# A change to a kernel

A Trainium2 kernel in raw Bass. Each change is traced through the code before it is run; then its result is given, and at the end why.

## The inputs

From the reference program:

~~~python
kernel_name = 'mk_seq_preln_d1_jaxref_r8_4b14d4'
_drawn_inputs = setup_inputs
def setup_inputs(seed: int=0):
    np.random.seed(seed)
    _w = jnp.asarray
    def _L0_attn_setup():
        import jax, jax.numpy as jnp
        import numpy as np
        HEADS = 16
        def _fm(t):
            return jax.nn.elu(t) + 1.0
        key = jax.random.key(seed)
        ks = jax.random.split(key, 9)
        B, N, D = (4, 1024, 128)
        s = 1.0 / np.sqrt(D)
        return {'x': jax.random.normal(ks[0], (B, N, D), dtype=jnp.float32), 'wq': jax.random.normal(ks[1], (D, D), dtype=jnp.float32) * s, 'bq': jnp.zeros((D,), dtype=jnp.float32), 'wk': jax.random.normal(ks[2], (D, D), dtype=jnp.float32) * s, 'bk': jnp.zeros((D,), dtype=jnp.float32), 'wv': jax.random.normal(ks[3], (D, D), dtype=jnp.float32) * s, 'bv': jnp.zeros((D,), dtype=jnp.float32), 'wo': jax.random.normal(ks[4], (D, D), dtype=jnp.float32) * s, 'bo': jnp.zeros((D,), dtype=jnp.float32)}
    _L0_attn_in = _L0_attn_setup()
    def _L0_ffn_setup():
        import jax, jax.numpy as jnp
        import numpy as np
        B, S, D, E, F = (2, 256, 128, 8, 512)
        key = jax.random.key(seed)
        ks = jax.random.split(key, 4)
        return {'hidden_states': jax.random.normal(ks[0], (B, S, D), dtype=jnp.float32), 'Wr': jax.random.normal(ks[1], (D, E), dtype=jnp.float32) * (1.0 / np.sqrt(D)), 'W1': jax.random.normal(ks[2], (E, D, F), dtype=jnp.float32) * (1.0 / np.sqrt(D)), 'b1': jnp.zeros((E, F), dtype=jnp.float32), 'W2': jax.random.normal(ks[3], (E, F, D), dtype=jnp.float32) * (1.0 / np.sqrt(F)), 'b2': jnp.zeros((E, D), dtype=jnp.float32)}
    _L0_ffn_in = _L0_ffn_setup()
    _d = {'L0_attn_x': _L0_attn_in['x'], 'L0_attn_wq': _L0_attn_in['wq'], 'L0_attn_bq': _L0_attn_in['bq'], 'L0_attn_wk': _L0_attn_in['wk'], 'L0_attn_bk': _L0_attn_in['bk'], 'L0_attn_wv': _L0_attn_in['wv'], 'L0_attn_bv': _L0_attn_in['bv'], 'L0_attn_wo': _L0_attn_in['wo'], 'L0_attn_bo': _L0_attn_in['bo'], 'L0_ffn_Wr': _L0_ffn_in['Wr'], 'L0_ffn_W1': _L0_ffn_in['W1'], 'L0_ffn_b1': _L0_ffn_in['b1'], 'L0_ffn_W2': _L0_ffn_in['W2'], 'L0_ffn_b2': _L0_ffn_in['b2']}
    _x0 = _d['L0_attn_x']
    _d['L0_attn_x'] = jax.random.normal(jax.random.fold_in(jax.random.key(seed), 1), (4, 512, 128), dtype=_x0.dtype)
    del _x0
    return _d
def setup_inputs(seed=0):
    import zlib
    import numpy as np
    out = dict(_drawn_inputs(seed))
    spreads = {'L0_attn_bq': (0.0, 2.0),
     'L0_attn_bk': (0.0, 2.0),
     'L0_attn_bv': (0.0, 0.1),
     'L0_attn_bo': (0.0, 0.1),
     'L0_ffn_b1': (0.0, 0.314),
     'L0_ffn_b2': (0.0, 0.1)}
    factors = {}
    for name, (base, spread) in spreads.items():
        noise = np.random.default_rng([zlib.crc32(name.encode()), seed]).standard_normal(out[name].shape)
        drawn = base * np.exp(spread * noise) if base else spread * noise
        out[name] = jnp.asarray(drawn.astype(out[name].dtype))
    for name, factor in factors.items():
        out[name] = (out[name] * factor).astype(out[name].dtype)
    return out
~~~

## The kernel

This version passes the check below.

~~~python
from contextlib import ExitStack
import concourse.bass as bass
from concourse import mybir
F32 = mybir.dt.float32
F16 = mybir.dt.float16
BF16 = mybir.dt.bfloat16
I32 = mybir.dt.int32
U32 = mybir.dt.uint32
ALU = mybir.AluOpType
ACT = mybir.ActivationFunctionType
AX_X = mybir.AxisListType.X
P = 128
HEADS = 16
LN_EPS = 1e-5
DEN_EPS = 1e-6
WARM_START = 14
WARM_ROUTING = 42
WARM_FIRST = 4
WARM_LAST = (3, 6, 10, 1, 3, 5)
VEC = 2
def preln_linear_attention_moe(nc, x, wq, bq, wk, bk, wv, bv, wo, bo, Wr, W1, b1, W2, b2, out):
    B, N, D = x.shape
    E, _, F = W1.shape
    assert D == P and N % P == 0 and F % P == 0
    J = N // P
    T = B * J
    TOK = B * N
    HD = D // HEADS
    FC = F // P
    SLOT_TILES = T + E - 1
    RING = 4
    W1_RING = 3
    SHIFT = 7
    PROB, NUMBER = D, D + 1
    TAIL = D + 4
    ROW = D + TAIL
    REGION = TOK + P
    NV = D + 1
    ND = D + HEADS
    CNT = J * E
    SKIP = 2 * TOK
    assert P == 1 << SHIFT
    with ExitStack() as ctx:
        def sb(name, shape, dt=F32):
            return ctx.enter_context(nc.sbuf_tensor(name, shape, dt))
        def ps(name, shape, dt=F32):
            return ctx.enter_context(nc.psum_tensor(name, shape, dt))
        def sem(name):
            return ctx.enter_context(nc.semaphore(name))
        rows_dram = nc.dram_tensor("routed_rows", [(E + 1) * REGION, ROW], F32, kind="Internal").ap()
        x_sb = sb("x_sb", [P, T, D])
        wq_sb = sb("wq_sb", [P, D])
        wkv_sb = sb("wkv_sb", [P, 2 * D])
        wo_sb = sb("wo_sb", [P, D])
        wr_sb = sb("wr_sb", [P, E])
        w1_sb = sb("w1_sb", [P, E, F])
        w2_sb = [sb(f"w2_sb{c}", [P, E, D]) for c in range(FC)]
        b1_rows = sb("b1_rows", [E * FC, P])
        b1_sb = sb("b1_sb", [P, E * FC])
        b2_sb = sb("b2_sb", [P, E * D])
        bias_in = sb("bias_in", [P, 4 * D])
        bias_b = sb("bias_b", [P, 4 * D])
        bias_hi = sb("bias_hi", [P, 4 * D], BF16)
        bias_rest = sb("bias_rest", [P, 4 * D])
        bias_mid = sb("bias_mid", [P, 4 * D], BF16)
        part_mask = sb("part_mask", [P, 1])
        part_step = sb("part_step", [P, 2])
        bias_rows = sb("bias_rows", [P, 4 * D], BF16)
        ident = sb("ident", [P, P])
        head_mask = sb("head_mask", [P, D])
        head_sel = sb("head_sel", [P, HEADS])
        before = sb("before", [P, P], F16)
        ones16 = sb("ones16", [P, P], F16)
        ones_bf = sb("ones_bf", [P, N], BF16)
        region = sb("region", [P, J, E])
        tile_row0 = sb("tile_row0", [P, SLOT_TILES])
        tile_no = sb("tile_no", [P, SLOT_TILES, E - 1])
        ones_e = sb("ones_e", [P, E])
        pad_rows = sb("pad_rows", [P, ROW])
        minus_half = sb("minus_half", [P, J])
        st1 = sb("st1", [P, T, 6])
        mv1 = sb("mv1", [P, T, 2])
        ve1 = sb("ve1", [P, T])
        nm1 = sb("nm1", [P, T])
        rs1 = sb("rs1", [P, T])
        nmr1 = sb("nmr1", [P, T])
        xn = sb("xn", [P, T, D])
        xnT = sb("xnT", [P, T, D])
        e_q = sb("e_q", [P, 2, N])
        qT = sb("qT", [P, B, N])
        e_k = sb("e_k", [P, 2 * J, D])
        k_sb = sb("k_sb", [P, T, D])
        v_sb = sb("v_sb", [P, T, NV])
        kvd = sb("kvd", [P, B, ND])
        den = sb("den", [P, T, HEADS])
        zed = sb("zed", [P, T, HEADS])
        sc = sb("sc", [P, T, D])
        scT = sb("scT", [P, T, D])
        st2 = sb("st2", [P, T, 6])
        mv2 = sb("mv2", [P, T, 2])
        ve2 = sb("ve2", [P, T])
        nm2 = sb("nm2", [P, T])
        rs2 = sb("rs2", [P, T])
        rows = sb("rows", [P, T, ROW])
        hT = sb("hT", [P, T, D])
        lmax = sb("lmax", [P, T])
        lm = sb("lm", [P, T, E])
        pick = sb("pick", [P, T, E])
        first = sb("first", [P, T])
        onehot = sb("onehot", [P, T, E], F16)
        total = sb("total", [P, B, E], F16)
        ex = sb("ex", [P, T, E])
        exsum = sb("exsum", [P, T])
        rk_m = sb("rk_m", [P, T, E])
        rank = sb("rank", [P, T])
        slot_at = sb("slot_at", [P, T], I32)
        count_up = sb("count_up", [P, E], I32)
        tiles_e = sb("tiles_e", [P, E], I32)
        tiles_incl = sb("tiles_incl", [P, E])
        past = sb("past", [P, SLOT_TILES, E - 1])
        tile_expert = sb("tile_expert", [P, SLOT_TILES + 1], I32)
        step_e = sb("step_e", [P, 2, E - 1])
        stepped = sb("stepped", [P, 2, SLOT_TILES, E - 1])
        stepped_n = sb("stepped_n", [P, 2, SLOT_TILES])
        start_own = sb("start_own", [P, SLOT_TILES])
        last_first = sb("last_first", [P, 1])
        tile_start = sb("tile_start", [P, SLOT_TILES + 1], I32)
        again = sb("again", [P, SLOT_TILES])
        skip_row = sb("skip_row", [P, SLOT_TILES], I32)
        part_no = sb("part_no", [P, 1])
        slot = sb("slot", [P, SLOT_TILES, ROW])
        tT = sb("tT", [P, RING, P])
        w1_st = sb("w1_st", [P, W1_RING, F])
        hid = sb("hid", [P, 2, FC, P])
        yb = sb("yb", [P, 2, D])
        pair23 = ps("bank23", [P, 2, 512])
        pair56 = ps("bank56", [P, 2, 512])
        bank = {i: ps(f"bank{i}", [P, 512]) for i in (0, 1, 4, 7)}
        bank |= {2: pair23[:, 0], 3: pair23[:, 1], 5: pair56[:, 0], 6: pair56[:, 1]}
        xnT_ps = bank[0]
        att_ps = bank[1]
        q_ps = bank[1]
        kv_ps = pair23[:].rearrange("p a (j c) -> p (a j) c", j=2)
        ks_ps = bank[4]
        hT_ps = bank[4]
        nd_ps = pair56[:].rearrange("p a (j c) -> p (a j) c", j=2)
        scT_ps = bank[7]
        lg_ps = bank[7][:, 0:J * E]
        rk_ps = bank[0][:, 0:J * E]
        b1_ps = bank[5]
        cnt_ps = bank[0]
        warm_ps = bank[2]
        tT_ps = [bank[0], bank[4]]
        hid_ps = [bank[2], bank[3]]
        y_ps = [bank[5], bank[6]]
        x_in = [sem(f"x_in{b}") for b in range(B)]
        wq_in, wkv_in, bias_in_s, wo_in, wr_in = sem("wq_in"), sem("wkv_in"), sem("bias_in_s"), sem("wo_in"), sem("wr_in")
        b1_in, b2_in, w1_in, w2_in = sem("b1_in"), sem("b2_in"), sem("w1_in"), sem("w2_in")
        pool_set, pool_const = sem("pool_set"), sem("pool_const")
        masks_s, xnv_s, dve_const, bias_ch, bias_done = sem("masks_s"), sem("xnv_s"), sem("dve_const"), sem("bias_ch"), sem("bias_done")
        st1_s, mv1_s, ve1_s, rs1_s, nmr1_s, xn_s = sem("st1_s"), sem("mv1_s"), sem("ve1_s"), sem("rs1_s"), sem("nmr1_s"), sem("xn_s")
        xnT_mm, xnT_s = sem("xnT_mm"), sem("xnT_s")
        q_mm, eq_s, q_s = sem("q_mm"), sem("eq_s"), sem("q_s")
        kv_mm, ek_s, k_s, v_s = sem("kv_mm"), sem("ek_s"), sem("k_s"), sem("v_s")
        ks_mm, kvd_s = sem("ks_mm"), sem("kvd_s")
        nd_mm, den_s, zed_s, sc_s = sem("nd_mm"), sem("den_s"), sem("zed_s"), sem("sc_s")
        scT_mm, scT_s = sem("scT_mm"), sem("scT_s")
        att_mm, x1_s = sem("att_mm"), sem("x1_s")
        st2_s, mv2_s, ve2_s, rs2_s, h_s = sem("st2_s"), sem("mv2_s"), sem("ve2_s"), sem("rs2_s"), sem("h_s")
        hT_mm, hT_s = sem("hT_mm"), sem("hT_s")
        lg_mm, lmax_s, lm_s, pick_s, first_s, onehot_s, total_s = (sem("lg_mm"), sem("lmax_s"), sem("lm_s"), sem("pick_s"),
                                                                  sem("first_s"), sem("onehot_s"), sem("total_s"))
        ex_s, exsum_s, prob_s = sem("ex_s"), sem("exsum_s"), sem("prob_s")
        rk_mm, rkm_s, rank_s, slot_at_s, number_s = sem("rk_mm"), sem("rkm_s"), sem("rank_s"), sem("slot_at_s"), sem("number_s")
        rows_out, pads_out = sem("rows_out"), sem("pads_out")
        cnt_mm, route_ch, tile_expert_s, tile_start_s = (sem("cnt_mm"), sem("route_ch"), sem("tile_expert_s"),
                                                         sem("tile_start_s"))
        b1_mm, b1_s = sem("b1_mm"), sem("b1_s")
        slot_in = [sem(f"slot_in{i}") for i in range(SLOT_TILES)]
        y_out = sem("y_out")
        tT_mm, tT_s, w1_s = sem("tT_mm"), sem("tT_s"), sem("w1_s")
        hid_mm, hid_s, y_mm, yb_s, y_s = sem("hid_mm"), sem("hid_s"), sem("y_mm"), sem("yb_s"), sem("y_s")
        block = ctx.enter_context(nc.Block())
        x_v = x.rearrange("b (p j) d -> b p j d", j=J)
        out_flat = out.rearrange("b n d -> (b n) d")
        def tiles(b):
            return slice(b * J, (b + 1) * J)
        def tile_values(engine, table, top):
            return nc.values_load_multi_w_load_instructions(
                table[0:1, 0:SLOT_TILES], engines=[engine], min_val=0, max_val=top,
                skip_runtime_bounds_check_because="sums of counts of tokens and tiles, which the shapes bound")[1]
        @block.sync
        def _(sp):
            sp.dma_start(x_sb[:, tiles(0), :], x_v[0]).then_inc(x_in[0], 16)
            sp.dma_start(x_sb[:, tiles(1), :], x_v[1]).then_inc(x_in[1], 16)
            for i, bias in enumerate((bq, bk, bv, bo)):
                sp.dma_start(bias_in[:, i * D:(i + 1) * D], bias.partition_broadcast(P)).then_inc(bias_in_s, 16)
            for b in range(2, B):
                sp.dma_start(x_sb[:, tiles(b), :], x_v[b]).then_inc(x_in[b], 16)
            sp.dma_start(wo_sb[:], wo).then_inc(wo_in, 16)
            sp.dma_start(wr_sb[:], Wr).then_inc(wr_in, 16)
            sp.dma_start(b1_rows[:], b1.rearrange("e (c p) -> (e c) p", p=P)).then_inc(b1_in, 16)
            for h in range(2):
                es = slice(h * E // 2, (h + 1) * E // 2)
                sp.dma_start(w1_sb[:, es, :], W1[es].rearrange("e d f -> d e f")).then_inc(w1_in, 16)
            for c in range(FC):
                sp.dma_start(w2_sb[c][:], W2[:, c * P:(c + 1) * P, :].rearrange("e p d -> p e d")).then_inc(w2_in, 16)
            sp.dma_start(b2_sb[:], b2.rearrange("e d -> (e d)").partition_broadcast(P)).then_inc(b2_in, 16)
            sp.wait_ge(number_s, 2)
            sp.dma_start(rows_dram.rearrange("(r n) c -> r n c", n=REGION)[0:E, REGION - P:, :].rearrange("r p c -> p r c"),
                         pad_rows[:].unsqueeze(1).broadcast_to([P, E, ROW])).then_inc(pads_out, 16)
            sp.wait_ge(tile_start_s, 1)
            at = tile_values(mybir.EngineType.SP, tile_start, (E + 1) * REGION - P)
            sp.wait_ge(pads_out, 16)
            sp.wait_ge(rows_out, 16 * T)
            for i in range(SLOT_TILES):
                sp.dma_start(slot[:, i, :], rows_dram[bass.ds(at[i], P), :]).then_inc(slot_in[i], 16)
            sp.wait_ge(y_out, 16 * SLOT_TILES)
        @block.gpsimd
        def _(pool):
            n = [0]
            def cleared(ins):
                n[0] += 1
                ins.then_inc(pool_set, 1)
                pool.wait_ge(pool_set, n[0])
            def select(t, pattern, cm, op, fill, base=0):
                return pool.affine_select(out=t, in_=t, compare_op=op, fill=fill, base=base, pattern=pattern,
                                          channel_multiplier=cm)
            cleared(pool.memset(ident[:], 0.0))
            select(ident[:], [[-1, P]], 1, ALU.not_equal, 1.0).then_inc(pool_const, 1)
            pool.memset(minus_half[:], -0.5).then_inc(pool_const, 1)
            cleared(pool.memset(part_mask[:], 1.0))
            select(part_mask[:], [[0, 1]], -1, ALU.is_ge, 0.0, base=2).then_inc(masks_s, 1)
            cleared(pool.memset(part_step[:], -1.0))
            select(part_step[:], [[-1, 2]], 1, ALU.is_ge, 0.0, base=-1).then_inc(masks_s, 1)
            def ln_scale(b, mv_s, mv, ve_s, ve, nm, rs_s, rs):
                pool.wait_ge(mv_s, J * (b + 1))
                pool.tensor_scalar(ve[:, tiles(b)], mv[:, tiles(b), 1], LN_EPS, None, ALU.add).then_inc(ve_s, 1)
                pool.tensor_scalar(nm[:, tiles(b)], mv[:, tiles(b), 0], -1.0, None, ALU.mult).then_inc(ve_s, 1)
                pool.wait_ge(ve_s, 2 * (b + 1))
                pool.tensor_tensor(rs[:, tiles(b)], ve[:, tiles(b)], minus_half[:], ALU.pow).then_inc(rs_s, 1)
                pool.wait_ge(rs_s, b + 1)
            def ln1(b):
                ln_scale(b, mv1_s, mv1, ve1_s, ve1, nm1, rs1_s, rs1)
                pool.tensor_tensor(nmr1[:, tiles(b)], nm1[:, tiles(b)], rs1[:, tiles(b)], ALU.mult).then_inc(nmr1_s, 1)
            def ln2(b):
                if b == B - 1:
                    pool.wait_ge(ve2_s, 2 * (b + 1))
                    pool.tensor_tensor(rs2[:, tiles(b)], ve2[:, tiles(b)], minus_half[:], ALU.pow).then_inc(rs2_s, 1)
                    return
                ln_scale(b, mv2_s, mv2, ve2_s, ve2, nm2, rs2_s, rs2)
                for t in range(b * J, (b + 1) * J):
                    pool.tensor_scalar(rows[:, t, 0:D], rows[:, t, D:2 * D], nm2[:, t:t + 1], rs2[:, t:t + 1],
                                       ALU.add, ALU.mult).then_inc(h_s, 1)
            def scatter_rows(b):
                pool.wait_ge(slot_at_s, b + 1)
                pool.wait_ge(prob_s, b + 1)
                pool.wait_ge(h_s, J * (b + 1))
                for t in range(b * J, (b + 1) * J):
                    pool.indirect_dma_start(
                        out=rows_dram, out_offset=bass.IndirectOffsetOnAxis(ap=slot_at[:, t:t + 1].bitcast(U32), axis=0),
                        in_=rows[:, t, :], in_offset=None, bounds_check=(E + 1) * REGION - 1, oob_is_err=False)\
                        .then_inc(rows_out, 16)
            def scatter_output(i):
                pool.wait_ge(y_s, i + 1)
                pool.indirect_dma_start(
                    out=out_flat,
                    out_offset=bass.IndirectOffsetOnAxis(ap=slot[:, i, D + NUMBER:D + NUMBER + 1].bitcast(U32), axis=0),
                    in_=slot[:, i, D:2 * D], in_offset=None, bounds_check=TOK - 1, oob_is_err=False)\
                    .then_inc(y_out, 16)
            ln1(0)
            cleared(pool.memset(head_mask[:], 1.0))
            hm = head_mask[:].rearrange("p (h e) -> p h e", e=HD)
            cleared(select(hm, [[-HD, HEADS], [0, HD]], 1, ALU.is_ge, 0.0))
            cleared(select(hm, [[HD, HEADS], [0, HD]], -1, ALU.is_ge, 0.0, base=HD - 1))
            cleared(pool.memset(head_sel[:], 1.0))
            cleared(select(head_sel[:], [[-HD, HEADS]], 1, ALU.is_ge, 0.0))
            select(head_sel[:], [[HD, HEADS]], -1, ALU.is_ge, 0.0, base=HD - 1).then_inc(pool_const, 1)
            ln1(1)
            cleared(pool.memset(before[:], 1.0))
            select(before[:], [[1, P]], -1, ALU.is_gt, 0.0).then_inc(pool_const, 1)
            pool.iota(region[:], pattern=[[0, J], [-1, E]], base=E, channel_multiplier=0,
                      allow_small_or_imprecise_dtypes=True).then_inc(pool_const, 1)
            ln1(2)
            ln1(3)
            pool.wait_ge(dve_const, 6)
            pool.iota(rows[:, :, D + NUMBER].bitcast(I32), pattern=[[N, B], [1, J]], base=0, channel_multiplier=J)\
                .then_inc(number_s, 1)
            pool.iota(pad_rows[:, D + NUMBER:D + NUMBER + 1].bitcast(I32), pattern=[[0, 1]], base=SKIP,
                      channel_multiplier=0).then_inc(number_s, 1)
            pool.iota(tile_row0[:], pattern=[[P, SLOT_TILES]], base=E * REGION, channel_multiplier=0,
                      allow_small_or_imprecise_dtypes=True).then_inc(pool_const, 1)
            pool.iota(part_no[:], pattern=[[0, 1]], base=0, channel_multiplier=1,
                      allow_small_or_imprecise_dtypes=True).then_inc(pool_const, 1)
            pool.iota(tile_no[:], pattern=[[1, SLOT_TILES], [0, E - 1]], base=0, channel_multiplier=0,
                      allow_small_or_imprecise_dtypes=True).then_inc(pool_const, 1)
            pool.wait_ge(number_s, 1)
            ln2(0)
            ln2(1)
            scatter_rows(0)
            ln2(2)
            scatter_rows(1)
            ln2(3)
            scatter_rows(2)
            scatter_rows(3)
            for i in range(SLOT_TILES):
                scatter_output(i)
        @block.scalar
        def _(act):
            act.dma_start(wq_sb[:], wq).then_inc(wq_in, 16)
            act.dma_start(wkv_sb[:, 0:D], wk).then_inc(wkv_in, 16)
            act.dma_start(wkv_sb[:, D:2 * D], wv).then_inc(wkv_in, 16)
            act.preload_act_table(ACT.Exp)
            def normalise(b):
                act.wait_ge(x_in[b], 16)
                act.wait_ge(nmr1_s, b + 1)
                for t in range(b * J, (b + 1) * J - (VEC if b == 0 else 0)):
                    act.activation(xn[:, t, :], x_sb[:, t, :], ACT.Identity, bias=nmr1[:, t:t + 1],
                                   scale=rs1[:, t:t + 1]).then_inc(xn_s, 1)
            def copy_xnT(b):
                act.wait_ge(xnT_mm, b + 1)
                act.copy(xnT[:, tiles(b), :], xnT_ps[:].rearrange("p (j d) -> p j d", j=J)).then_inc(xnT_s, 1)
            def exp_q(b):
                act.wait_ge(q_mm, b + 1)
                act.activation(e_q[:, b % 2, :], q_ps[:], ACT.Exp, bias=-1.0).then_inc(eq_s, 1)
            def exp_k_copy_v(b):
                for h in range(2):
                    act.wait_ge(kv_mm, 2 * b + h + 1)
                    ts = slice(b * J + 2 * h, b * J + 2 * h + 2)
                    kv = kv_ps[:, 2 * h:2 * h + 2, :]
                    es = slice(b % 2 * J + 2 * h, b % 2 * J + 2 * h + 2)
                    act.activation(e_k[:, es, :], kv[:, :, 0:D], ACT.Exp, bias=-1.0).then_inc(ek_s, 1)
                    act.copy(v_sb[:, ts, 0:D], kv[:, :, D:2 * D]).then_inc(v_s, 1)
            def copy_scT(b):
                act.wait_ge(scT_mm, b + 1)
                act.copy(scT[:, tiles(b), :], scT_ps[:].rearrange("p (j d) -> p j d", j=J)).then_inc(scT_s, 1)
            def copy_hT(b):
                act.wait_ge(hT_mm, b + 1)
                act.copy(hT[:, tiles(b), :], hT_ps[:].rearrange("p (j d) -> p j d", j=J)).then_inc(hT_s, 1)
            def exp_logits(b):
                act.wait_ge(lm_s, b + 1)
                act.activation(ex[:, tiles(b), :], lm[:, tiles(b), :], ACT.Exp).then_inc(ex_s, 1)
            normalise(0)
            for s in range(B + 2):
                if s < B:
                    copy_xnT(s)
                    if s + 1 < B:
                        normalise(s + 1)
                if 3 <= s <= B:
                    exp_logits(s - 3)
                if s < B:
                    exp_q(s)
                    exp_k_copy_v(s)
                if 1 <= s <= B:
                    copy_scT(s - 1)
                if s >= 2:
                    copy_hT(s - 2)
                if s == B:
                    exp_logits(s - 2)
            exp_logits(B - 1)
            act.wait_ge(b1_mm, 1)
            act.copy(b1_sb[:], b1_ps[:, 0:E * FC]).then_inc(b1_s, 1)
            act.preload_act_table(ACT.Gelu)
            act.wait_ge(tile_expert_s, 1)
            expert = tile_values(mybir.EngineType.Activation, tile_expert, E - 1)
            def copy_tT(i):
                act.wait_ge(tT_mm, i + 1)
                act.copy(tT[:, i % RING, :], tT_ps[i % 2][:, 0:P]).then_inc(tT_s, 1)
            def gelu(i):
                act.wait_ge(hid_mm, i + 1)
                for c in range(FC):
                    act.activation(hid[:, i % 2, c, :], hid_ps[i % 2][:, c * P:(c + 1) * P], ACT.Gelu,
                                   bias=b1_sb[:, bass.ds(expert[i] * FC + c, 1)]).then_inc(hid_s, 1)
            copy_tT(0)
            copy_tT(1)
            gelu(0)
            for i in range(SLOT_TILES):
                if i + 2 < SLOT_TILES:
                    copy_tT(i + 2)
                if i + 1 < SLOT_TILES:
                    gelu(i + 1)
        @block.vector
        def _(dve):
            dve.memset(ones_bf[:], 1.0).then_inc(dve_const, 1)
            dve.memset(ones16[:], 1.0).then_inc(dve_const, 1)
            dve.memset(ones_e[:], 1.0).then_inc(dve_const, 1)
            dve.memset(v_sb[:, :, D:NV], 1.0).then_inc(dve_const, 1)
            dve.memset(rows[:, :, 2 * D:ROW], 0.0).then_inc(dve_const, 1)
            dve.memset(pad_rows[:], 0.0).then_inc(dve_const, 1)
            def moments(t0, src, st_s, st, mv_s, mv):
                for t in range(t0, t0 + J):
                    dve.bn_stats(st[:, t, :], src[:, t, :]).then_inc(st_s, 1)
                for t in range(t0, t0 + J):
                    dve.wait_ge(st_s, t + 1)
                    dve.bn_aggr(mv[:, t, :], st[:, t, :]).then_inc(mv_s, 1)
            def moments1(b):
                dve.wait_ge(x_in[b], 16)
                moments(b * J, x_sb, st1_s, st1, mv1_s, mv1)
            def bias_parts():
                c = [0]
                def step(ins):
                    c[0] += 1
                    ins.then_inc(bias_ch, 1)
                    dve.wait_ge(bias_ch, c[0])
                dve.wait_ge(bias_in_s, 64)
                dve.wait_ge(masks_s, 2)
                dve.tensor_scalar(bias_b[:, 2 * D:], bias_in[:, 2 * D:], part_mask[:], None, ALU.mult)\
                    .then_inc(bias_ch, 1)
                c[0] += 1
                step(dve.tensor_scalar(bias_b[:, 0:2 * D], bias_in[:, 0:2 * D], 1.0, part_mask[:], ALU.add, ALU.mult))
                step(dve.tensor_copy(bias_hi[:], bias_b[:]))
                step(dve.scalar_tensor_tensor(out=bias_rest[:], in0=bias_hi[:], scalar=part_step[:, 0:1],
                                              in1=bias_b[:], op0=ALU.mult, op1=ALU.add))
                step(dve.tensor_copy(bias_mid[:], bias_rest[:]))
                dve.scalar_tensor_tensor(out=bias_rows[:], in0=bias_mid[:], scalar=part_step[:, 1:2],
                                         in1=bias_rest[:], op0=ALU.mult, op1=ALU.add).then_inc(bias_done, 1)
            def feature_q(b):
                dve.wait_ge(eq_s, b + 1)
                dve.scalar_tensor_tensor(out=qT[:, b, :], in0=e_q[:, b % 2, :], scalar=1.0, in1=q_ps[:], op0=ALU.min,
                                         op1=ALU.max).then_inc(q_s, 1)
            def feature_k(b):
                for h in range(2):
                    ts = slice(b * J + 2 * h, b * J + 2 * h + 2)
                    es = slice(b % 2 * J + 2 * h, b % 2 * J + 2 * h + 2)
                    kv = kv_ps[:, 2 * h:2 * h + 2, :]
                    dve.wait_ge(v_s, 2 * b + h + 1)
                    dve.scalar_tensor_tensor(out=k_sb[:, ts, :], in0=e_k[:, es, :], scalar=1.0, in1=kv[:, :, 0:D],
                                             op0=ALU.min, op1=ALU.max).then_inc(k_s, 1)
            def head_blocks(b):
                dve.wait_ge(ks_mm, b + 1)
                if b == 0:
                    dve.wait_ge(pool_const, 3)
                dve.tensor_tensor(kvd[:, b, 0:D], ks_ps[:, 0:D], head_mask[:], ALU.mult).then_inc(kvd_s, 1)
                dve.tensor_scalar(kvd[:, b, D:ND], head_sel[:], ks_ps[:, D:NV], None, ALU.mult).then_inc(kvd_s, 1)
            def attend(b):
                dve.wait_ge(nd_mm, b + 1)
                dve.tensor_scalar(den[:, tiles(b), :], nd_ps[:, :, D:ND], DEN_EPS, None, ALU.add).then_inc(den_s, 1)
                dve.wait_ge(den_s, b + 1)
                dve.reciprocal(zed[:, tiles(b), :], den[:, tiles(b), :]).then_inc(zed_s, 1)
                dve.wait_ge(zed_s, b + 1)
                dve.tensor_tensor(sc[:, tiles(b), :].rearrange("p j (h e) -> p j h e", e=HD),
                                  nd_ps[:, :, 0:D].rearrange("p j (h e) -> p j h e", e=HD),
                                  zed[:, tiles(b), :].unsqueeze(3).broadcast_to([P, J, HEADS, HD]), ALU.mult)\
                    .then_inc(sc_s, 1)
            def residual(b):
                dve.wait_ge(att_mm, b + 1)
                dve.tensor_tensor(rows[:, tiles(b), D:2 * D], att_ps[:].rearrange("p (j d) -> p j d", j=J),
                                  x_sb[:, tiles(b), :], ALU.add).then_inc(x1_s, 1)
                dve.wait_ge(x1_s, b + 1)
                moments(b * J, rows[:, :, D:2 * D], st2_s, st2, mv2_s, mv2)
            def last_scales(b):
                dve.wait_ge(mv2_s, J * (b + 1))
                dve.tensor_scalar(ve2[:, tiles(b)], mv2[:, tiles(b), 1], LN_EPS, None, ALU.add).then_inc(ve2_s, 1)
                dve.tensor_scalar(nm2[:, tiles(b)], mv2[:, tiles(b), 0], -1.0, None, ALU.mult).then_inc(ve2_s, 1)
            def last_rows(b):
                dve.wait_ge(ve2_s, 2 * (b + 1))
                dve.wait_ge(rs2_s, b + 1)
                for t in range(b * J, (b + 1) * J):
                    dve.tensor_scalar(rows[:, t, 0:D], rows[:, t, D:2 * D], nm2[:, t:t + 1], rs2[:, t:t + 1],
                                      ALU.add, ALU.mult).then_inc(h_s, 1)
            def route(b):
                ts = tiles(b)
                lg = lg_ps.rearrange("p (j e) -> p j e", j=J)
                dve.wait_ge(lg_mm, b + 1)
                dve.tensor_reduce(lmax[:, ts], lg, AX_X, ALU.max).then_inc(lmax_s, 1)
                dve.wait_ge(lmax_s, b + 1)
                dve.tensor_tensor(lm[:, ts, :], lg, lmax[:, ts].unsqueeze(2).broadcast_to([P, J, E]), ALU.subtract)\
                    .then_inc(lm_s, 1)
                dve.wait_ge(lm_s, b + 1)
                if b == 0:
                    dve.wait_ge(pool_const, 5)
                dve.scalar_tensor_tensor(out=pick[:, ts, :], in0=lm[:, ts, :], scalar=0.0, in1=region[:],
                                         op0=ALU.is_equal, op1=ALU.mult).then_inc(pick_s, 1)
                dve.wait_ge(pick_s, b + 1)
                dve.tensor_reduce(first[:, ts], pick[:, ts, :], AX_X, ALU.max).then_inc(first_s, 1)
                dve.wait_ge(first_s, b + 1)
                dve.tensor_tensor(onehot[:, ts, :], region[:], first[:, ts].unsqueeze(2).broadcast_to([P, J, E]),
                                  ALU.is_equal).then_inc(onehot_s, 1)
                dve.wait_ge(onehot_s, b + 1)
                with nc.allow_low_precision(reason="counts up to the tiles of a batch"):
                    dve.tensor_reduce(total[:, b, :], onehot[:, ts, :].rearrange("p j e -> p e j"), AX_X, ALU.add)\
                        .then_inc(total_s, 1)
            def top_probability(b):
                dve.wait_ge(ex_s, b + 1)
                dve.tensor_reduce(exsum[:, tiles(b)], ex[:, tiles(b), :], AX_X, ALU.add).then_inc(exsum_s, 1)
                dve.wait_ge(exsum_s, b + 1)
                dve.reciprocal(rows[:, tiles(b), 2 * D], exsum[:, tiles(b)]).then_inc(prob_s, 1)
            def slots(b):
                ts = tiles(b)
                if b < B - 1:
                    dve.wait_ge(rk_mm, b + 1)
                dve.tensor_tensor(rk_m[:, ts, :], rk_ps.rearrange("p (j e) -> p j e", j=J),
                                  onehot[:, ts, :], ALU.mult).then_inc(rkm_s, 1)
                dve.wait_ge(rkm_s, b + 1)
                dve.tensor_reduce(rank[:, ts], rk_m[:, ts, :], AX_X, ALU.add).then_inc(rank_s, 1)
                dve.wait_ge(rank_s, b + 1)
                dve.scalar_tensor_tensor(out=slot_at[:, ts], in0=first[:, ts], scalar=float(REGION), in1=rank[:, ts],
                                         op0=ALU.mult, op1=ALU.add).then_inc(slot_at_s, 1)
            moments1(0)
            moments1(1)
            dve.wait_ge(nmr1_s, 1)
            for t in range(J - VEC, J):
                dve.tensor_scalar(xn[:, t, :], x_sb[:, t, :], rs1[:, t:t + 1], nmr1[:, t:t + 1], ALU.mult, ALU.add)\
                    .then_inc(xnv_s, 1)
            bias_parts()
            for b in range(2, B):
                moments1(b)
            for s in range(B + 2):
                if 1 <= s <= B:
                    head_blocks(s - 1)
                if 3 <= s <= B:
                    route(s - 3)
                if s < B:
                    feature_q(s)
                if 1 <= s <= B:
                    attend(s - 1)
                if s < B:
                    feature_k(s)
                if 3 <= s <= B:
                    top_probability(s - 3)
                    slots(s - 3)
                if 1 <= s <= B:
                    residual(s - 1)
                if s == B:
                    last_scales(B - 1)
                if s >= B:
                    route(s - 2)
                if s == B:
                    last_rows(B - 1)
                    top_probability(B - 2)
                    slots(B - 2)
            top_probability(B - 1)
            c = [0]
            def step(ins):
                c[0] += 1
                ins.then_inc(route_ch, 1)
                dve.wait_ge(route_ch, c[0])
            dve.wait_ge(pool_const, 8)
            dve.wait_ge(cnt_mm, 1)
            cnt = cnt_ps[:, CNT:CNT + E]
            slots(B - 1)
            step(dve.tensor_scalar(count_up[:], cnt, float(P - 1), None, ALU.add))
            step(dve.tensor_scalar(tiles_e[:], count_up[:], SHIFT, None, ALU.logical_shift_right))
            dve.scalar_tensor_tensor(out=step_e[:, 1, :], in0=cnt[:, 1:E], scalar=float(P - 1 - REGION),
                                     in1=count_up[:, 0:E - 1], op0=ALU.add, op1=ALU.subtract).then_inc(route_ch, 1)
            c[0] += 1
            step(dve.tensor_tensor_scan(tiles_incl[:], ones_e[:], tiles_e[:], 0.0, ALU.mult, ALU.add))
            step(dve.tensor_tensor(past[:], tile_no[:],
                                   tiles_incl[:, 0:E - 1].unsqueeze(1).broadcast_to([P, SLOT_TILES, E - 1]), ALU.is_ge))
            with nc.allow_low_precision(reason="whole numbers up to the number of experts"):
                dve.tensor_reduce(tile_expert[:, 0:SLOT_TILES], past[:], AX_X, ALU.add).then_inc(tile_expert_s, 1)
            dve.tensor_scalar(last_first[:], count_up[:, 0:1], float(E * REGION - P - (P - 1)), None, ALU.add)\
                .then_inc(route_ch, 1)
            c[0] += 1
            step(dve.tensor_scalar(step_e[:, 0, :], tiles_e[:, 0:E - 1], float(-P), float(-REGION), ALU.mult, ALU.add))
            step(dve.tensor_tensor(stepped[:], past[:].unsqueeze(1).broadcast_to([P, 2, SLOT_TILES, E - 1]),
                                   step_e[:].unsqueeze(2).broadcast_to([P, 2, SLOT_TILES, E - 1]), ALU.mult))
            step(dve.tensor_reduce(stepped_n[:], stepped[:], AX_X, ALU.add))
            step(dve.tensor_tensor(start_own[:], stepped_n[:, 0, :], tile_row0[:], ALU.add))
            dve.scalar_tensor_tensor(out=tile_start[:, 0:SLOT_TILES], in0=stepped_n[:, 1, :], scalar=last_first[:],
                                     in1=start_own[:], op0=ALU.add, op1=ALU.min).then_inc(tile_start_s, 1)
            step(dve.scalar_tensor_tensor(out=again[:], in0=stepped_n[:, 1, :], scalar=last_first[:], in1=start_own[:],
                                          op0=ALU.add, op1=ALU.subtract))
            step(dve.tensor_scalar(again[:], again[:], part_no[:], 0.0, ALU.add, ALU.is_lt))
            dve.tensor_scalar(skip_row[:], again[:], float(SKIP), None, ALU.mult).then_inc(route_ch, 1)
            dve.wait_ge(tile_expert_s, 1)
            expert = tile_values(mybir.EngineType.DVE, tile_expert, E - 1)
            def stage_w1(i):
                if i >= W1_RING:
                    dve.wait_ge(hid_mm, i - W1_RING + 1)
                dve.tensor_copy(w1_st[:, i % W1_RING, :],
                                w1_sb[:].rearrange("p e f -> p (e f)")[:, bass.ds(expert[i] * F, F)]).then_inc(w1_s, 1)
            def output_rows(i):
                dve.wait_ge(y_mm, i + 1)
                dve.tensor_tensor(yb[:, i % 2, :], y_ps[i % 2][:, 0:D], b2_sb[:, bass.ds(expert[i] * D, D)], ALU.add)\
                    .then_inc(yb_s, 1)
                at = slot[:, i, D + NUMBER:D + NUMBER + 1].bitcast(I32)
                dve.tensor_tensor(at, at, skip_row[:, i:i + 1], ALU.max)
                dve.wait_ge(yb_s, i + 1)
                dve.scalar_tensor_tensor(out=slot[:, i, D:2 * D], in0=yb[:, i % 2, :],
                                         scalar=slot[:, i, D + PROB:D + PROB + 1], in1=slot[:, i, D:2 * D],
                                         op0=ALU.mult, op1=ALU.add).then_inc(y_s, 1)
            dve.wait_ge(w1_in, 32)
            for i in range(W1_RING):
                stage_w1(i)
            dve.wait_ge(b2_in, 16)
            for i in range(SLOT_TILES):
                if i + W1_RING < SLOT_TILES:
                    stage_w1(i + W1_RING)
                dve.wait_ge(slot_in[i], 16)
                output_rows(i)
        @block.tensor
        def _(pe):
            def normalised_T(b):
                if b == 0:
                    pe.wait_ge(pool_const, 1)
                else:
                    pe.wait_ge(xnT_s, b)
                for j in range(J):
                    if b:
                        pe.wait_ge(xn_s, b * J + j + 1 - VEC)
                    elif j < J - VEC:
                        pe.wait_ge(xn_s, j + 1)
                    else:
                        pe.wait_ge(xnv_s, j + 1 - (J - VEC))
                    last = pe.transpose(xnT_ps[:, j * P:(j + 1) * P], xn[:, b * J + j, :], ident[:])
                last.then_inc(xnT_mm, 1)
            def product_ks(b):
                pe.wait_ge(k_s, 2 * (b + 1))
                pe.wait_ge(v_s, 2 * (b + 1))
                if b == 0:
                    pe.wait_ge(dve_const, 6)
                if b >= 2:
                    pe.wait_ge(hT_s, b - 1)
                for j in range(J):
                    t = b * J + j
                    last = pe.matmul(ks_ps[:, 0:NV], k_sb[:, t, :], v_sb[:, t, :], start=j == 0, stop=j == J - 1)
                last.then_inc(ks_mm, 1)
            def product_q(b):
                pe.wait_ge(xnT_s, b + 1)
                if b == 0:
                    pe.wait_ge(wq_in, 16)
                elif b >= 2:
                    pe.wait_ge(x1_s, b - 1)
                else:
                    pe.wait_ge(q_s, b)
                pe.matmul(q_ps[:], wq_sb[:], xnT[:, tiles(b), :].rearrange("p j d -> p (j d)"), start=True, stop=False)
                if b == 0:
                    pe.wait_ge(bias_done, 1)
                pe.matmul(q_ps[:], bias_rows[:, 0:D], ones_bf[:], start=False, stop=True).then_inc(q_mm, 1)
            def product_kv(b):
                if b == 0:
                    pe.wait_ge(wkv_in, 32)
                else:
                    pe.wait_ge(k_s, 2 * b)
                    pe.wait_ge(v_s, 2 * b)
                for j in range(J):
                    dst = kv_ps[:, j, :]
                    pe.matmul(dst, xnT[:, b * J + j, :], wkv_sb[:], start=True, stop=False)
                    last = pe.matmul(dst, ones_bf[:, 0:P], bias_rows[:, D:3 * D], start=False, stop=True)
                    if j % 2:
                        last.then_inc(kv_mm, 1)
            def product_nd(b):
                pe.wait_ge(q_s, b + 1)
                pe.wait_ge(kvd_s, 2 * (b + 1))
                if b >= 1:
                    pe.wait_ge(sc_s, b)
                for j in range(J):
                    last = pe.matmul(nd_ps[:, j, 0:ND], qT[:, b, j * P:(j + 1) * P],
                                     kvd[:, b, :], start=True, stop=True)
                last.then_inc(nd_mm, 1)
            def scores_T(b):
                pe.wait_ge(sc_s, b + 1)
                if b >= 2:
                    pe.wait_ge(lm_s, b - 1)
                for j in range(J):
                    last = pe.transpose(scT_ps[:, j * P:(j + 1) * P], sc[:, b * J + j, :], ident[:])
                last.then_inc(scT_mm, 1)
            def rows_T(b):
                pe.wait_ge(kvd_s, 2 * min(b + 2, B))
                for j in range(J):
                    pe.wait_ge(h_s, b * J + j + 1)
                    last = pe.transpose(hT_ps[:, j * P:(j + 1) * P], rows[:, b * J + j, 0:D], ident[:])
                last.then_inc(hT_mm, 1)
            def product_o(b):
                pe.wait_ge(scT_s, b + 1)
                pe.wait_ge(q_s, min(b + 2, B))
                if b == 0:
                    pe.wait_ge(wo_in, 16)
                for j in range(J):
                    dst = att_ps[:, j * D:(j + 1) * D]
                    pe.matmul(dst, scT[:, b * J + j, :], wo_sb[:], start=True, stop=False)
                    last = pe.matmul(dst, ones_bf[:, 0:P], bias_rows[:, 3 * D:4 * D], start=False, stop=True)
                last.then_inc(att_mm, 1)
            def logits(b):
                pe.wait_ge(hT_s, b + 1)
                pe.wait_ge(scT_s, min(b + 2, B))
                if b == B - 1:
                    pe.wait_ge(lm_s, b)
                if b == 0:
                    pe.wait_ge(wr_in, 16)
                for j in range(J):
                    last = pe.matmul(lg_ps[:, j * E:(j + 1) * E], hT[:, b * J + j, :], wr_sb[:], start=True, stop=True)
                last.then_inc(lg_mm, 1)
            def rank_sums(b):
                if b == 0:
                    pe.wait_ge(pool_const, 4)
                pe.wait_ge(onehot_s, b + 1)
                pe.wait_ge(xnT_s, B)
                if b >= 1:
                    pe.wait_ge(rkm_s, b)
                pe.wait_ge(total_s, b + 1)
                t0 = b * J
                rk = rk_ps
                pe.matmul(rk, before[:], onehot[:, tiles(b), :].rearrange("p j e -> p (j e)"), start=True, stop=False)
                for a in range(b):
                    pe.matmul(rk.rearrange("p (j e) -> p j e", e=E), ones16[:],
                              total[:, a:a + 1, :].broadcast_to([P, J, E]), start=False, stop=False)
                for j in range(J - 1):
                    last = pe.matmul(rk[:, (j + 1) * E:].rearrange("p (j e) -> p j e", e=E), ones16[:],
                                     onehot[:, t0 + j:t0 + j + 1, :].broadcast_to([P, J - 1 - j, E]), start=False,
                                     stop=j == J - 2)
                if b < B - 1:
                    last.then_inc(rk_mm, 1)
                    return
                for a in range(B):
                    last = pe.matmul(cnt_ps[:, CNT:CNT + E], ones16[:], total[:, a, :], start=a == 0, stop=a == B - 1)
                last.then_inc(cnt_mm, 1)
            def keep_warm(n):
                for _ in range(n):
                    pe.matmul(warm_ps[:], ones_bf[:, 0:P], ones_bf[:], start=True, stop=True)
            pe.wait_ge(dve_const, 1)
            keep_warm(WARM_START)
            for s in range(B + 2):
                if s < B:
                    normalised_T(s)
                if s == 0:
                    keep_warm(WARM_FIRST)
                if 1 <= s <= B:
                    product_ks(s - 1)
                if s < B:
                    product_q(s)
                if s == B:
                    keep_warm(WARM_LAST[0])
                if 1 <= s <= B:
                    product_nd(s - 1)
                if s < B:
                    product_kv(s)
                if 3 <= s <= B:
                    rank_sums(s - 3)
                if s == B:
                    keep_warm(WARM_LAST[1])
                if 1 <= s <= B:
                    scores_T(s - 1)
                if s >= 2:
                    rows_T(s - 2)
                if 1 <= s <= B:
                    product_o(s - 1)
                if s == B + 1:
                    keep_warm(WARM_LAST[4])
                if s >= 2:
                    logits(s - 2)
                if s == B:
                    keep_warm(WARM_LAST[2])
                    rank_sums(B - 2)
                    keep_warm(WARM_LAST[3])
            pe.wait_ge(b1_in, 16)
            pe.wait_ge(sc_s, B)
            pe.transpose(b1_ps[:, 0:E * FC], b1_rows[:], ident[0:E * FC, 0:E * FC]).then_inc(b1_mm, 1)
            keep_warm(WARM_LAST[5])
            rank_sums(B - 1)
            keep_warm(WARM_ROUTING)
            pe.wait_ge(tile_expert_s, 1)
            expert = tile_values(mybir.EngineType.PE, tile_expert, E - 1)
            def slots_T(i):
                if i >= 2:
                    pe.wait_ge(tT_s, i - 1)
                pe.wait_ge(slot_in[i], 16)
                pe.transpose(tT_ps[i % 2][:, 0:P], slot[:, i, 0:D], ident[:]).then_inc(tT_mm, 1)
            def hidden(i):
                pe.wait_ge(tT_s, i + 1)
                pe.wait_ge(w1_s, i + 1)
                if i >= 2:
                    pe.wait_ge(hid_s, (i - 1) * FC)
                for c in range(FC):
                    last = pe.matmul(hid_ps[i % 2][:, c * P:(c + 1) * P], w1_st[:, i % W1_RING, c * P:(c + 1) * P],
                                     tT[:, i % RING, :], start=True, stop=True)
                last.then_inc(hid_mm, 1)
            def down(i):
                if i == 0:
                    pe.wait_ge(w2_in, 16 * FC)
                pe.wait_ge(hid_s, (i + 1) * FC)
                if i >= 2:
                    pe.wait_ge(yb_s, i - 1)
                for c in range(FC):
                    last = pe.matmul(y_ps[i % 2][:, 0:D], hid[:, i % 2, c, :],
                                     w2_sb[c][:].rearrange("p e d -> p (e d)")[:, bass.ds(expert[i] * D, D)],
                                     start=c == 0, stop=c == FC - 1)
                last.then_inc(y_mm, 1)
            pe.wait_ge(b1_s, 1)
            slots_T(0)
            slots_T(1)
            hidden(0)
            for i in range(SLOT_TILES):
                if i + 2 < SLOT_TILES:
                    slots_T(i + 2)
                if i + 1 < SLOT_TILES:
                    hidden(i + 1)
                down(i)
_INS = ['L0_attn_x', 'L0_attn_wq', 'L0_attn_bq', 'L0_attn_wk', 'L0_attn_bk', 'L0_attn_wv', 'L0_attn_bv', 'L0_attn_wo',
        'L0_attn_bo', 'L0_ffn_Wr', 'L0_ffn_W1', 'L0_ffn_b1', 'L0_ffn_W2', 'L0_ffn_b2']
def kernel(**inputs):
    import numpy as _np
    import concourse.bacc as _bacc
    from concourse import mybir as _mybir
    from concourse.bass_utils import run_bass_kernel_spmd as _run
    nc = _bacc.Bacc("TRN2", target_bir_lowering=False, num_devices=1)
    arrays, args = {}, []
    for name in _INS:
        a = _np.ascontiguousarray(inputs[name])
        arrays[f"in_{name}_dram"] = a
        args.append(nc.dram_tensor(f"in_{name}_dram", a.shape, _mybir.dt.from_np(a.dtype), kind="ExternalInput").ap())
    shape = inputs['L0_attn_x'].shape
    args.append(nc.dram_tensor("out_0_dram", shape, _mybir.dt.float32, kind="ExternalOutput").ap())
    preln_linear_attention_moe(nc, *args)
    r = _run(nc, [arrays], core_ids=[0])
    return r.results[0]["out_0_dram"]
~~~

## The check

Each version is built for the chip and then run in the instruction-level simulator with its race detector on. The run must end, and the outputs must be finite and agree with the reference within bounds. A version can fail by a data race, a semaphore race, a deadlock, NaN or inf, wrong values, a read of memory that it has not written, or a refusal by the build. The simulator fills memory that was never written with NaN and refuses most reads of bytes that still belong to an earlier tile.

## Change 1, to the kernel above

~~~diff
--- before.py
+++ after.py
@@ -29,7 +29,7 @@
     FC = F // P
     SLOT_TILES = T + E - 1
     RING = 4
-    W1_RING = 3
+    W1_RING = 6
     SHIFT = 7
     PROB, NUMBER = D, D + 1
     TAIL = D + 4
@@ -53,7 +53,6 @@
         wkv_sb = sb("wkv_sb", [P, 2 * D])
         wo_sb = sb("wo_sb", [P, D])
         wr_sb = sb("wr_sb", [P, E])
-        w1_sb = sb("w1_sb", [P, E, F])
         w2_sb = [sb(f"w2_sb{c}", [P, E, D]) for c in range(FC)]
         b1_rows = sb("b1_rows", [E * FC, P])
         b1_sb = sb("b1_sb", [P, E * FC])
@@ -155,7 +154,8 @@
         y_ps = [bank[5], bank[6]]
         x_in = [sem(f"x_in{b}") for b in range(B)]
         wq_in, wkv_in, bias_in_s, wo_in, wr_in = sem("wq_in"), sem("wkv_in"), sem("bias_in_s"), sem("wo_in"), sem("wr_in")
-        b1_in, b2_in, w1_in, w2_in = sem("b1_in"), sem("b2_in"), sem("w1_in"), sem("w2_in")
+        b1_in, b2_in, w2_in = sem("b1_in"), sem("b2_in"), sem("w2_in")
+        w1_in = [sem(f"w1_in{k}") for k in range(W1_RING)]
         pool_set, pool_const = sem("pool_set"), sem("pool_const")
         masks_s, xnv_s, dve_const, bias_ch, bias_done = sem("masks_s"), sem("xnv_s"), sem("dve_const"), sem("bias_ch"), sem("bias_done")
         st1_s, mv1_s, ve1_s, rs1_s, nmr1_s, xn_s = sem("st1_s"), sem("mv1_s"), sem("ve1_s"), sem("rs1_s"), sem("nmr1_s"), sem("xn_s")
@@ -178,7 +178,7 @@
         b1_mm, b1_s = sem("b1_mm"), sem("b1_s")
         slot_in = [sem(f"slot_in{i}") for i in range(SLOT_TILES)]
         y_out = sem("y_out")
-        tT_mm, tT_s, w1_s = sem("tT_mm"), sem("tT_s"), sem("w1_s")
+        tT_mm, tT_s = sem("tT_mm"), sem("tT_s")
         hid_mm, hid_s, y_mm, yb_s, y_s = sem("hid_mm"), sem("hid_s"), sem("y_mm"), sem("yb_s"), sem("y_s")
         block = ctx.enter_context(nc.Block())
         x_v = x.rearrange("b (p j) d -> b p j d", j=J)
@@ -200,21 +200,30 @@
             sp.dma_start(wo_sb[:], wo).then_inc(wo_in, 16)
             sp.dma_start(wr_sb[:], Wr).then_inc(wr_in, 16)
             sp.dma_start(b1_rows[:], b1.rearrange("e (c p) -> (e c) p", p=P)).then_inc(b1_in, 16)
-            for h in range(2):
-                es = slice(h * E // 2, (h + 1) * E // 2)
-                sp.dma_start(w1_sb[:, es, :], W1[es].rearrange("e d f -> d e f")).then_inc(w1_in, 16)
             for c in range(FC):
                 sp.dma_start(w2_sb[c][:], W2[:, c * P:(c + 1) * P, :].rearrange("e p d -> p e d")).then_inc(w2_in, 16)
             sp.dma_start(b2_sb[:], b2.rearrange("e d -> (e d)").partition_broadcast(P)).then_inc(b2_in, 16)
             sp.wait_ge(number_s, 2)
             sp.dma_start(rows_dram.rearrange("(r n) c -> r n c", n=REGION)[0:E, REGION - P:, :].rearrange("r p c -> p r c"),
                          pad_rows[:].unsqueeze(1).broadcast_to([P, E, ROW])).then_inc(pads_out, 16)
+            w1_rows = W1.rearrange("e d f -> (e d) f")
+            def stage_w1(i):
+                if i >= W1_RING:
+                    sp.wait_ge(hid_mm, i - W1_RING + 1)
+                sp.dma_start(w1_st[:, i % W1_RING, :], w1_rows[bass.ds(expert[i] * D, D), :])\
+                    .then_inc(w1_in[i % W1_RING], 16)
+            sp.wait_ge(tile_expert_s, 1)
+            expert = tile_values(mybir.EngineType.SP, tile_expert, E - 1)
+            stage_w1(0)
+            stage_w1(1)
             sp.wait_ge(tile_start_s, 1)
             at = tile_values(mybir.EngineType.SP, tile_start, (E + 1) * REGION - P)
             sp.wait_ge(pads_out, 16)
             sp.wait_ge(rows_out, 16 * T)
             for i in range(SLOT_TILES):
                 sp.dma_start(slot[:, i, :], rows_dram[bass.ds(at[i], P), :]).then_inc(slot_in[i], 16)
+                if i + 2 < SLOT_TILES:
+                    stage_w1(i + 2)
             sp.wait_ge(y_out, 16 * SLOT_TILES)
         @block.gpsimd
         def _(pool):
@@ -565,11 +574,6 @@
             dve.tensor_scalar(skip_row[:], again[:], float(SKIP), None, ALU.mult).then_inc(route_ch, 1)
             dve.wait_ge(tile_expert_s, 1)
             expert = tile_values(mybir.EngineType.DVE, tile_expert, E - 1)
-            def stage_w1(i):
-                if i >= W1_RING:
-                    dve.wait_ge(hid_mm, i - W1_RING + 1)
-                dve.tensor_copy(w1_st[:, i % W1_RING, :],
-                                w1_sb[:].rearrange("p e f -> p (e f)")[:, bass.ds(expert[i] * F, F)]).then_inc(w1_s, 1)
             def output_rows(i):
                 dve.wait_ge(y_mm, i + 1)
                 dve.tensor_tensor(yb[:, i % 2, :], y_ps[i % 2][:, 0:D], b2_sb[:, bass.ds(expert[i] * D, D)], ALU.add)\
@@ -580,13 +584,8 @@
                 dve.scalar_tensor_tensor(out=slot[:, i, D:2 * D], in0=yb[:, i % 2, :],
                                          scalar=slot[:, i, D + PROB:D + PROB + 1], in1=slot[:, i, D:2 * D],
                                          op0=ALU.mult, op1=ALU.add).then_inc(y_s, 1)
-            dve.wait_ge(w1_in, 32)
-            for i in range(W1_RING):
-                stage_w1(i)
             dve.wait_ge(b2_in, 16)
             for i in range(SLOT_TILES):
-                if i + W1_RING < SLOT_TILES:
-                    stage_w1(i + W1_RING)
                 dve.wait_ge(slot_in[i], 16)
                 output_rows(i)
         @block.tensor
@@ -759,7 +758,7 @@
                 pe.transpose(tT_ps[i % 2][:, 0:P], slot[:, i, 0:D], ident[:]).then_inc(tT_mm, 1)
             def hidden(i):
                 pe.wait_ge(tT_s, i + 1)
-                pe.wait_ge(w1_s, i + 1)
+                pe.wait_ge(w1_in[i % W1_RING], 16 * (i // W1_RING + 1))
                 if i >= 2:
                     pe.wait_ge(hid_s, (i - 1) * FC)
                 for c in range(FC):
~~~

### Trace

1. The diff, in order.
   - `W1_RING` goes from 3 to 6, so `w1_st` is `[P, 6, F]`.
   - `w1_sb` is removed.
   - `w1_in` becomes six semaphores, and `w1_s` is removed.
   - SP loses the two bulk W1 loads. It gains `tile_expert_s` and `expert`, two early `stage_w1` calls, and `stage_w1(i + 2)` after each slot load.
   - DVE loses `stage_w1`, its `hid_mm` waits, the `w1_in` wait and the `w1_s` increments.
   - PE `hidden` waits on `w1_in[i % W1_RING]`.

2. Sizes. J = 4, T = 16, E = 8, F = 512, FC = 4, SLOT_TILES = 23. `w1_sb` held 8*512*4 = 16384 bytes per partition. `w1_st` grows from 6144 to 12288 bytes. SBUF use falls by 10240 bytes. Semaphores rise by five for the list and fall by one for `w1_s`. The list is a little over one hundred in all, against the 256 on the core, of which some are reserved.

3. The new DMA. `w1_rows` is `[1024, 512]`, and `bass.ds(expert[i] * D, D)` starts at 896 at most, so it ends at row 1024. The destination `w1_st[:, k, :]` is 128 partitions by 512 floats. Row e*128+d goes to partition d, the layout that `w1_sb[d, e, :]` had. The matmul reads column block c of slot i % 6, the same expert slice as before. Values agree.

4. Does SP read `tile_expert` too early? `sp.wait_ge(tile_expert_s, 1)` precedes `tile_values`, and DVE increments that semaphore on the reduce that writes the table. `expert` is assigned before `stage_w1(0)` is called. SP now holds 23 expert values and 23 start values. The Trainium skill does not say how many registers a sequencer has, and the printed lines show no refusal, so this remains a small build risk.

5. Ring reuse. `stage_w1(0)` to `stage_w1(5)` write slots 0 to 5 with no wait. `stage_w1(6)` waits for `hid_mm` >= 1, which `hidden(0)` posts after its last matmul read slot 0. In the middle, `stage_w1(14)` waits for 9 and writes slot 2, last read by `hidden(8)`. The last, `stage_w1(22)`, waits for 17 and writes slot 4, last read by `hidden(16)`. No WAR is open.

6. Can two DMAs in flight fill one semaphore? `w1_in[0]` serves i = 0, 6, 12, 18. DMA 6 is issued after `hid_mm` >= 1, and `hidden(0)` had already waited for `w1_in[0]` >= 16. So at most one DMA per semaphore is in flight. `hidden(6)` waits for 32, `hidden(22)` waits for `w1_in[4]` at 16*(3+1) = 64, and loads 4, 10, 16, 22 give 64. The counts match.

7. Deadlock on SP? After slot load i comes `stage_w1(i + 2)`, waiting for `hid_mm` >= i - 3. At i = 4 that needs `hidden(0)`. Ahead of it PE runs `slots_T(0)` and `slots_T(1)`, whose slot loads are already issued. At i = 20 it needs 17, so `hidden(16)`, and PE before that needs `slots_T(17)` and earlier slots, all issued. `down` and `gelu` before it also use lower indices. SP's earlier wait on `tile_expert_s` comes after the pad write and after every load that DVE or PE need for routing. No cycle forms.

8. Now the removed DVE block. The waits that go are `w1_in` >= 32 and the `hid_mm` waits; the increments of `w1_s` go as well. Which orders rested on them? PSUM bank 0 first: `slots_T(0)` overwrites `cnt_ps` and `rk_ps`, read by `slots(B - 1)` and the `cnt` steps. PE waits for `slot_in[0]`, whose DMA follows `tile_start_s`, posted after those reads were complete. That order survives without `w1_s`. Banks 2 and 3 were last read in the attention phase, and `b1_s` plus `tT_s` keep `hidden(0)` behind it.

9. The next neighbour is `skip_row`. DVE writes it with `dve.tensor_scalar(skip_row[:], again[:], float(SKIP), None, ALU.mult).then_inc(route_ch, 1)`. This is not wrapped in `step`, and no later line waits on `route_ch`. Its first reader is `dve.tensor_tensor(at, at, skip_row[:, i:i + 1], ALU.max)` in `output_rows(0)`, on the same engine.

10. What ordered the pair before? After `skip_row`, DVE issued `stage_w1(0)`, whose completion raised `w1_s`. PE waited for `w1_s` >= 1 in `hidden(0)`, then `hid_mm`, `hid_s` and `y_mm` followed, and DVE waited for `y_mm` >= 1. A later DVE instruction had therefore completed before the read was issued, so the write was covered.

11. What orders it now? Between the write and the read DVE has these waits: `tile_expert_s` >= 1, posted before `skip_row`; `b2_in` >= 16, from a free DMA; `slot_in[0]` >= 16, which follows `tile_start_s`, posted by the instruction before the two `again` steps; and `y_mm` >= 1. That last now descends from `w1_in[0]`, `tT_s`, `slot_in[0]` and `tile_expert_s`, none posted at or after the `skip_row` write. The `again` steps wait on `route_ch` only up to the in-place `again`. The `yb` add lies between, but its `yb_s` is waited on only after the `at` instruction.

12. Does queue order on DVE suffice? The Trainium skill's VectorE page states that the drain does not make a same-engine read-after-write safe without a semaphore. The same page notes that one intervening DVE op removed the stale read on silicon, and here the `yb` add intervenes. So bytes may well be right on the chip, but no semaphore path connects the two accesses. The rest of this kernel puts a wait on each such chain: `step`, `yb_s`, `ve2_s`, `den_s`. A race detector that follows semaphores would report the pair for tile 0. From tile 1 on, `yb_s` >= 1 covers `skip_row`, since that add follows it in order.

13. Remaining places. `slot[:, i, ...]` is still guarded by `slot_in[i]`. The scatter of tile i reads `at` and the result after `y_s`. `b2_in` is still waited for. PE still waits for `w2_in`.

14. Forecast. The ring, its counts and SP's order hold. The fault is the lost `w1_s` path that tied `skip_row` to its first read. It is present on every schedule as an unordered DVE write and read, and would be reported as a data race at `output_rows(0)`. The lesser doubts are the register count on SP and whether the detector accepts the intervening op.

Verdict before the run: it fails with a data race (chance of passing: 22 in 100).

### Result

The version failed with a data race.

~~~text
RaceCondition: Single-core race (core 0)
READ(skip_row) without proper synchronization with prior op WRITE(skip_row) which is DVE instruction #179, but this READ is only synchronized with DVE instructions through #178.
Prior Instruction I-1885 : DVE TensorScalarPtr wait:S[route_ch]>=12 out=[dt.int32@skip_row_set:[[23, 128], [1, 23]]] in=[dt.float32@again_set:[[23, 128], [1, 23]], 4096] op0=AluOpType.mult reverse0=False op1=AluOpType.bypass reverse1=False apply_transpose=False is_tensor_scalar_addr=False is_scalar_tensor_tensor=False is_tensor_tensor_scan=False negate_second_output=False  update:S[route_ch]++1
Current Instruction I-1944 : DVE TensorTensor out=[dt.int32@slot_set+257:[[5980, 128], [1, 1]]] in=[dt.int32@slot_set+257:[[5980, 128], [1, 1]], dt.int32@skip_row_set:[[23, 128], [1, 1]]] op=AluOpType.max 
~~~

## Why change 1 failed

Another version passed the same check. Against the failing version:

~~~diff
--- before.py
+++ after.py
@@ -571,7 +571,7 @@
             step(dve.scalar_tensor_tensor(out=again[:], in0=stepped_n[:, 1, :], scalar=last_first[:], in1=start_own[:],
                                           op0=ALU.add, op1=ALU.subtract))
             step(dve.tensor_scalar(again[:], again[:], part_no[:], 0.0, ALU.add, ALU.is_lt))
-            dve.tensor_scalar(skip_row[:], again[:], float(SKIP), None, ALU.mult).then_inc(route_ch, 1)
+            step(dve.tensor_scalar(skip_row[:], again[:], float(SKIP), None, ALU.mult))
             dve.wait_ge(tile_expert_s, 1)
             expert = tile_values(mybir.EngineType.DVE, tile_expert, E - 1)
             def output_rows(i):
~~~

DVE writes `skip_row` with `dve.tensor_scalar(skip_row[:], again[:], float(SKIP), None, ALU.mult).then_inc(route_ch, 1)`. That raises `route_ch` to 13, but no later line waits for it. The last such wait, at 12, covers the in-place `again`, the instruction before the write; this fits the message's "through #178" against write #179. In `output_rows(0)`, `dve.tensor_tensor(at, at, skip_row[:, i:i + 1], ALU.max)` reads it. The waits between are `tile_expert_s`, `b2_in`, `slot_in[0]` and `y_mm`, and none descends from the write any more.

In the passing kernel DVE's `stage_w1(0)` came after the write. Its `w1_s` increment reached PE, and `hid_mm` and `y_mm` brought the order back. Change 1 moved that copy to SP.

The repair wraps the write in `step(...)`, so DVE waits for `route_ch` at 13: a real ordering, not a silencing.

The deciding rule fits the message: on VectorE a same-engine read needs a wait or an explicit drain covering the write. The VectorE page agrees that the drain does not make a read-after-write safe. It also reports that one intervening DVE op removed the stale reads it measured. The `yb` add intervenes here, so harm on a chip is unlikely but unsettled, and not run.

The trace in hindsight. Step 11 decided it: it listed every wait between the `skip_row` write and its first read and found none at or after the write. Step 10 named the lost `w1_s` path correctly. Recounted: `route_ch` 13 at the write, 10240 bytes freed, 64 for `w1_in[4]`, 17 for `stage_w1(22)`. 

The message settles step 14's doubt whether the detector accepts the intervening `yb` add: it does not, as step 12 expected. The passing version keeps SP's two tables of 23 values and the new ring, so step 4's register doubt about the build is closed too. No second fault was named.

To carry over. When a change moves work off an engine, list the semaphore paths that the removed instructions' increments carried back to that engine, and look for an earlier write there whose own increment no line waits on. On VectorE, queue order plus an intervening op does not satisfy the race check.
